# A change to a kernel

A Trainium2 kernel in raw Bass. Each change is traced through the code before it is run; then its result is given, and at the end why.

## The inputs

The reference program's inputs, by name, type and shape:

~~~text
x: float32 [16, 256, 256]
ctx_1024: float32 [16, 256, 256]
L0_attn_W_in: float32 [1024, 256]
L0_attn_b_in: float32 [1024]
L0_attn_conv_w: float32 [512, 1, 4]
L0_attn_conv_b: float32 [512]
L0_attn_W_ssm: float32 [32, 512]
L0_attn_b_ssm: float32 [32]
L0_attn_A: float32 [32, 32]
L0_attn_Bv: float32 [32]
L0_attn_Cv: float32 [32]
L0_attn_Dv: float32 [512]
L0_attn_W_out: float32 [256, 512]
L0_attn_b_out: float32 [256]
L0_xattn_Wq: float32 [256, 256]
L0_xattn_bq: float32 [256]
L0_xattn_Wk: float32 [256, 256]
L0_xattn_bk: float32 [256]
L0_xattn_Wv: float32 [256, 256]
L0_xattn_bv: float32 [256]
L0_xattn_Wo: float32 [256, 256]
L0_xattn_bo: float32 [256]
L0_ffn_Wr: float32 [256, 8]
L0_ffn_W1: float32 [8, 256, 1024]
L0_ffn_W2: float32 [8, 1024, 256]
~~~

## The kernel

This version passes the check below. Parts that the changes do not touch are left out, as marked.

~~~python
from contextlib import ExitStack
import concourse.bass as bass
from concourse import mybir
F32 = mybir.dt.float32
F32R = mybir.dt.float32r
BF16 = mybir.dt.bfloat16
I32 = mybir.dt.int32
U32 = mybir.dt.uint32
ALU = mybir.AluOpType
ACT = mybir.ActivationFunctionType
AX = mybir.AxisListType
P = 128
B, S, D = 16, 256, 256
H, NS, K = 512, 32, 4
NH, HD = 16, 16
E, CAP, F = 8, 640, 1024
NT = B * S
KD = D // P
# ... lines 19 to 26 left out
FAR = float(1 << 20)
ROW = D + 2
def need(eng, sem, value):
    if isinstance(value, int) and value <= 0:
        return
    eng.wait_ge(sem, value)
class Steps:
    def __init__(self, eng, sem, per_turn, turn):
        self.eng, self.sem, self.per_turn, self.turn, self.n = eng, sem, per_turn, turn, 0
    def done(self, instruction):
# ... lines 37 to 41 left out
def mixer_in(nc, T, PS, sem, c, dram):
    gated, s_all = c["gated"], c["s"]
# ... lines 44 to 52 left out
    xh = T("xh", [P, 2, MH, GT], F32)
    sgate = T("sgate", [P, MH, GT], F32)
    u = T("u", [P, Q4, NC, B], F32)
    a_rep = T("a_rep", [NS, 2, P], F32)
    a_tr = T("a_tr", [NS, 2, NS], F32)
    b_col = T("b_col", [P, 1], F32)
    pw = T("pw", [P, L, NS], F32)
    cw = T("cw", [P, S], F32)
    gw = T("gw", [P, L], F32)
    w_end = T("w_end", [P, Q4, 4, NS], F32)
    w_loc = T("w_loc", [P, Q4, NS], F32)
    w_lag = T("w_lag", [P, 4, 4, NS], F32)
    ends = T("ends", [P, 4, B], F32)
    ps_xh = PS("ps_xh", [P, 2, 512], F32)
    ps_gate = PS("ps_gate", [P, 2, 512], F32)
    ps_u = PS("ps_u", [P, 512], F32)
    ps_pow = PS("ps_pow", [P, 512], F32)
    ps_end = PS("ps_end", [P, 512], F32)
    ps_s = PS("ps_s", [P, 512], F32)
    w_here, x_here, a_here = sem("w_here"), [sem("x_even"), sem("x_odd")], sem("a_here")
    xh_mm, gate_mm, u_mm = sem("xh_mm"), sem("gate_mm"), sem("u_mm")
    pad_ready, conv_ready, xh_ready = sem("pad_ready"), sem("conv_ready"), sem("xh_ready")
    gate_ready, gated_done, u_ready = sem("gate_ready"), sem("gated_done"), sem("u_ready")
    pads_zero, conv_step = sem("pads_zero"), sem("conv_step")
    pow_mm, pow_copied, tables, zeroed = sem("pow_mm"), sem("pow_copied"), sem("tables"), sem("zeroed")
    end_mm, ends_ready, s_mm, s_ready = sem("end_mm"), sem("ends_ready"), sem("s_mm"), sem("s_ready")
    LEVELS = 8
    n_loads = 6
    with nc.Block() as block:
        @block.sync
        def _(sp):
# ... lines 84 to 96 left out
            sp.dma_start(bias_ssm[:], dram["b_ssm"]).then_inc(w_here, 16)
            def load_x(g, buf):
                sp.wait_ge(gate_mm, MH)
                sp.wait_ge(gate_mm, g * MH - MH)
                sp.dma_start(xt[:, buf], dram["x_t"][:, bass.ds(g * GT, GT)].rearrange("(k p) t -> p k t", p=P)
                             ).then_inc(x_here[buf], 16)
            with sp.Fori(1, NG // 2) as gg:
                load_x(gg * 2, 0)
                load_x(gg * 2 + 1, 1)
            for tile, source in c["loads"]:
                sp.dma_start(tile, source).then_inc(c["loaded"], 16)
            sp.wait_ge(c["blank_ready"], 2)
            sp.dma_start(dram["rows"].rearrange("(t p) r -> p t r", p=P),
                         c["blank"][:, None, :].to_broadcast([P, E * CAP // P, ROW])).then_inc(c["rows_blank"], 16)
        @block.gpsimd
        def _(pool):
            nc.gpsimd.memset(c["blank"][:, 0:D], 0.0).then_inc(c["blank_ready"], 1)
            nc.gpsimd.memset(c["blank"][:, D:ROW], FAR).then_inc(c["blank_ready"], 1)
            def gate_group(g, last):
                for m in range(MH):
                    pool.wait_ge(xh_ready, MH * g + m + 1)
                    pool.wait_ge(gate_ready, MH * g + m + 1)
                    nc.gpsimd.tensor_tensor(gated[:, m, bass.ds(g * GT, GT)], xh[:, last, m, :], sgate[:, m, :],
                                            ALU.mult).then_inc(gated_done, 1)
            with pool.Fori(0, NG // 2) as gg:
                for half in range(2):
                    gate_group(gg * 2 + half, half)
        @block.tensor
        def _(pe):
            pe.wait_ge(a_here, 80)
            for level in range(LEVELS):
# ... lines 128 to 131 left out
                pe.matmul(ps_pow[:, 0:n], a_rep[:, cur, :], cw[0:NS, 0:n], start=True, stop=True,
                          skip_group_check=True)
                if mats:
                    pe.matmul(ps_end[:, 0:n * NS], a_rep[:, cur, :],
                              pw[0:NS, 0:n, :].rearrange("p k n -> p (k n)"), start=True, stop=True,
                              skip_group_check=True)
                pe.matmul(ps_s[0:NS, 0:P], a_tr[:, cur, :], a_rep[:, cur, :], start=True, stop=True,
                          skip_group_check=True)
                pe.matmul(ps_s[0:NS, P:P + NS], a_rep[:, cur, 0:NS], a_tr[:, cur, :], start=True, stop=True,
                          skip_group_check=True).then_inc(pow_mm, 1)
# ... lines 142 to 178 left out
            for c4 in range(4):
                for q in range(Q4):
                    pe.matmul(ps_s[NS * c4:NS * (c4 + 1), 0:4 * B], w_loc[:, q, :], uc[:, q, c4],
                              start=(q == 0), stop=False, skip_group_check=True)
            pe.wait_ge(ends_ready, 1)
            for lag in range(4):
                mm = pe.matmul(ps_s[:, lag * B:4 * B], w_lag[:, lag].rearrange("p c n -> p (c n)"),
                               ends[:, 0:4 - lag, :].rearrange("p c b -> p (c b)"),
                               start=False, stop=(lag == 3), skip_group_check=True)
            mm.then_inc(s_mm, 1)
        @block.scalar
        def _(act):
            act.wait_ge(w_here, 16 * n_loads)
            act.wait_ge(pads_zero, 1)
            def silus(g, buf):
# ... lines 194 to 207 left out
                if not isinstance(g, int) or g >= 1:
# ... lines 209 to 215 left out
            def inject_out(g):
                act.wait_ge(u_mm, g + 1)
                src = ps_u[:].rearrange("p (b c q r) -> p r q c b", b=G, c=NC, q=Q4)
                for r in range(4):
                    rows = slice(NS * r, NS * (r + 1))
                    op = nc.scalar.activation(u[rows, :, :, bass.ds(g * G, G)], src[rows, r], ACT.Identity,
                                              bias=bias_ssm[rows, :])
# ... lines 223 to 230 left out
        def _(dve):
# ... lines 232 to 234 left out
            for level in range(LEVELS):
# ... lines 236 to 238 left out
                if n < S:
                    hi = min(2 * n, S)
                    last = nc.vector.tensor_copy(cw[:, n:hi], ps_pow[:, 0:hi - n])
# ... lines 242 to 251 left out
            for r in range(4):
                rows = slice(NS * r, NS * (r + 1))
                for q in range(Q4):
                    i = 4 * q + r
                    nc.vector.tensor_scalar(w_end[rows, q], pw[rows, L - 1 - i:L - i, :].to_broadcast([NS, 4, NS]),
                                            b_col[rows, 0:1], None, ALU.mult)
                    nc.vector.tensor_copy(w_loc[rows, q, i:L], gw[rows, 0:L - i])
                lags = w_lag[rows].rearrange("p a b n -> p (a b) n")
                last = nc.vector.tensor_copy(lags[:, r + 1:, 0:L],
                                             cw[rows, 1:1 + L * (L - 1 - r)].rearrange("p (l i) -> p l i", i=L))
            last.then_inc(tables, 1)
            def convolve(g):
                for m in range(MH):
# ... lines 265 to 269 left out
                    st.done(nc.vector.tensor_scalar(conv[:, b], xpad[:, b, :, 0:S], taps[:, m, 0:1],
                                                    bias_cv[:, m:m + 1], ALU.mult, ALU.add))
                    for k in range(1, K):
                        op = nc.vector.scalar_tensor_tensor(conv[:, b], xpad[:, b, :, k:k + S], taps[:, m, k:k + 1],
                                                            conv[:, b], ALU.mult, ALU.add)
                        if k < K - 1:
                            st.done(op)
# ... lines 277 to 282 left out
            for c4 in range(4):
                rows = slice(NS * c4, NS * (c4 + 1))
                last = nc.vector.tensor_copy(ends[rows], ps_end[rows, 0:NC * B].rearrange(
                    "p (cq c4 b) -> p c4 cq b", c4=4, b=B)[:, c4])
            last.then_inc(ends_ready, 1)
            dve.wait_ge(s_mm, 1)
            nc.vector.tensor_copy(s_all[:], ps_s[:, 0:4 * B].rearrange("p (c b) -> p c b", b=B)).then_inc(s_ready, 1)
            dve.wait_ge(s_ready, 1)
            dve.wait_ge(gated_done, MH * NG)
def attend(nc, T, PS, sem, c, dram):
    gated, s_all = c["gated"], c["s"]
    w, eye, ones, mask = c["w"], c["eye"], c["ones"], c["mask"]
    KT = S // P
    MR = 96
# ... lines 297 to 302 stand in the diff
    diag = T("diag", [P, 4, 64], F32)
    y = T("y", [P, MH, S], F32)
# ... lines 305 to 323 stand in the diff
    st3, mv3, ve3 = T("st3", [P, KT, 6], F32), T("mv3", [P, KT, 2], F32), T("ve3", [P, KT], F32)
    power = T("power", [P, KT], F32)
    lg, top, where = T("lg", [P, KT, E], F32), T("top", [P, KT, 8], F32), T("where", [P, KT, 8], U32)
    ntop, den, expert = T("ntop", [P, KT], F32), T("den", [P, KT], F32), T("expert", [P, KT], F32)
    el = T("el", [P, KT, E], F32)
    hot, carry = T("hot", [P, KT, E], BF16), T("carry", [P, E], BF16)
    tri, ones_b = T("tri", [P, P], BF16), T("ones_b", [P, P], BF16)
    sel, place = T("sel", [P, KT, E], F32), T("place", [P, KT], F32)
    over, slot0, slot = T("over", [P, KT], F32), T("slot0", [P, KT], F32), T("slot", [P, KT], F32)
# ... lines 333 to 336 left out
    ps_o = PS("ps_o", [P, 4, S], F32)
    ps_d = PS("ps_d", [P, 512], F32)
    ps_e = PS("ps_e", [P, 512], F32)
    hscr = c["hscr"]
    names = """setup_pool setup_dve setup_pe vo_row x_in0 x_in1 ctx_in0 ctx_in1 x_added
        sbc_mm k_mm v_mm wout_mm x1t_mm q_mm mt_mm diag_done y_done k_out q_out k_hi q_hi k_split q_split v_out r1_done var1_ready
        rstd1 x1_done x1_kept x1t_out m_out k_stored q_stored k_in00 k_in01 k_in10 k_in11 q_in00 q_in01 q_in10 q_in11
        m_in max_mm max_done att_mm exp_done pv_mm oraw_lo oraw_hi ot_mm on_done ont_mm ont_out oproj_mm r2_done
        var2_ready rstd2 x2_done x2t_mm x2t_out logit_mm lg_out top_out ntop_out sel_out place_out over_out den_done hot_ready cum_mm carry_ready
        var3_ready rstd3 dest_ready place_done pay_ready sent0 sent1 out_ready out_sent0 out_sent1
        d_step o_step r_step p_step stats1 stats2 stats3""".split()
# ... lines 348 to 361 left out
    def on(n, lag):
        return not isinstance(n, int) or 0 <= n - lag < B
    def use(j, per, parity):
        if isinstance(j, int):
# ... lines 366 to 369 left out
    def behind(n, h, slots):
        return (n - 2, h - slots, 2) if h >= slots else (n - 3, h - slots + NH, 3)
    with nc.Block() as block:
        @block.sync
        def _(sp):
# ... lines 375 to 385 left out
            def stack(j, p, lo):
                need(sp, s["att_mm"], (j - 2) * NH + HH * (lo + 1))
                heads = slice(HH * lo, HH * (lo + 1))
                for rows, src in ((slice(0, 32), slice(0, 32)), (slice(32, 48), slice(16, 32)),
                                  (slice(48, 64), slice(0, 16))):
                    sp.dma_start(kst[rows, p, heads, :].bitcast(F32), hscr[p, 0, lo][src]).then_inc(k_in[p][lo], 16)
                for rows in (slice(0, 32), slice(32, 64)):
                    sp.dma_start(qst[rows, p, heads, :].bitcast(F32), hscr[p, 1, lo]).then_inc(q_in[p][lo], 16)
            def store(j, p, which, split, stored):
                sp.wait_ge(split, j + 1)
                for m in range(KD):
                    sp.dma_start(hscr[p, which, m].rearrange("(c d) h t -> (d h) c t", c=2),
                                 half[:, :, m, :].bitcast(F32)).then_inc(stored, 16)
# ... lines 399 to 426 left out
            sp.wait_ge(s["y_done"], B)
            sp.dma_start(c["w1_raw"], dram["w1"][0:D, :].rearrange("(k p) f -> p k f", p=P)).then_inc(c["w1_in"], 16)
            sp.dma_start(c["w2_raw"], dram["w2"][0:F, :].rearrange("(k p) d -> p k d", p=P)).then_inc(c["w2_in"], 16)
# ... lines 430 to 432 left out
        def _(pool):
            nc.gpsimd.memset(power[:], -0.5).then_inc(s["setup_pool"], 1)
            pool.wait_ge(s["setup_pool"], 1)
            nc.gpsimd.memset(kst[64:P, :, :, :].bitcast(F32), 1.0).then_inc(s["setup_pool"], 1)
            pool.wait_ge(s["setup_pool"], 2)
            pool.wait_ge(c["rows_blank"], 16)
            def residual(j, p):
                pool.wait_ge(x_in[p], use(j, 16, p))
                own = Steps(pool, s["p_step"], 1, j)
                need(pool, s["r1_done"], j)
                own.done(nc.gpsimd.tensor_tensor(c["x2b"][:], xres[:],
                                                c["b_out"][:, None, :].to_broadcast([P, KT, D]), ALU.add))
# ... lines 445 to 451 stand in the diff
                if on(n, 0):
                    pool.wait_ge(s["var1_ready"], n + 1)
                    nc.gpsimd.tensor_tensor(ve1[:], ve1[:], power[:], ALU.pow).then_inc(s["rstd1"], 1)
                if on(n, 0):
                    pool.wait_ge(s["x1_done"], n + 1)
                    if isinstance(n, int) and n == 0:
                        pool.wait_ge(s["vo_row"], 1)
                    nc.gpsimd.tensor_tensor(gated[:, 0:KT, bass.ds(n * S, S)], x1[:],
                                            c["b_o"][:, None, :].to_broadcast([P, KT, D]), ALU.add
                                            ).then_inc(s["x1_kept"], 1)
                    split_lo(n, s["k_hi"], s["k_split"])
                if on(n, 4):
# ... lines 464 to 468 left out
                    for t in range(KT):
                        op = nc.gpsimd.tensor_scalar(c["twice"][:, p, t, :], pay[:, p, t, 0:D], mv3[:, t, 0:1],
                                                     ve3[:, t:t + 1], ALU.subtract, ALU.mult)
# ... lines 472 to 474 left out
                if on(n, 4):
# ... lines 476 to 478 left out
                    for t in range(KT):
                        nc.gpsimd.indirect_dma_start(
                            out=dram["rows"], out_offset=bass.IndirectOffsetOnAxis(ap=dest[:, p, t:t + 1], axis=0),
                            in_=pay[:, p, t, :], in_offset=None, bounds_check=E * CAP - 1, oob_is_err=False,
# ... lines 483 to 493 left out
        def _(pe):
# ... lines 495 to 506 left out
            def keys(j, p, m):
# ... lines 508 to 510 left out
                for k in range(KD):
                    mm = pe.matmul(ps_d[:, m * S:(m + 1) * S], w["k"][:, k, m * P:(m + 1) * P], ctx[:, p, k, :],
                                   start=(k == 0), stop=(k == KD - 1), skip_group_check=True)
                if m == KD - 1:
                    mm.then_inc(s["k_mm"], 1)
            def values(j, p, t, dense):
                if t == 0 and dense is not None:
                    pe.wait_ge(s["q_out"], dense + 1)
                for k in range(KD):
                    mm = pe.matmul(ps_d[:, t * D:(t + 1) * D], ctx[:, p, k, t * P:(t + 1) * P], w["v"][:, k, :],
                                   start=(k == 0), stop=(k == KD - 1), skip_group_check=True)
                if t == KT - 1:
                    mm.then_inc(s["v_mm"], 1)
            def mixer_out(j, t):
                if t == 0:
                    pe.wait_ge(s["y_done"], j + 1)
                for m in range(MH):
                    mm = pe.matmul(ps_d[:, t * D:(t + 1) * D], y[:, m, t * P:(t + 1) * P], w["out"][:, m, :],
                                   start=(m == 0), stop=(m == MH - 1), skip_group_check=True)
                if t == KT - 1:
                    mm.then_inc(s["wout_mm"], 1)
            def turn(ps, src, done):
# ... lines 533 to 535 left out
                mm.then_inc(done, 1)
            def queries(j, m):
                if m == 0:
                    pe.wait_ge(s["x1t_out"], j + 1)
                for k in range(KD):
                    mm = pe.matmul(ps_d[:, m * S:(m + 1) * S], w["q"][:, k, m * P:(m + 1) * P], x1t[:, k, :],
                                   start=(k == 0), stop=(k == KD - 1), skip_group_check=True)
                if m == KD - 1:
                    mm.then_inc(s["q_mm"], 1)
            def maxima_rows(j, p):
                pe.wait_ge(s["max_done"], NH * j + NH)
                for t in range(KT):
                    mm = pe.transpose(ps_m[0:NH, p, 0, t * P:(t + 1) * P], nmax[:, p, t, :], eye[:])
                mm.then_inc(s["mt_mm"], 1)
            def scores(j, p, h):
                if h % HH == 0:
                    pe.wait_ge(q_in[p][h // HH], use(j, QIN, p))
                    pe.wait_ge(k_in[p][h // HH], use(j, KIN, p))
                if h == 2:
                    need(pe, s["m_out"], j)
                else:
                    need(pe, s["max_done"], NH * j + (h if h == 1 else h - 1))
                for t in range(KT):
                    mm = pe.matmul(ps_m[:, (h + (h > 0) + p) % 2, t, :], qst[0:MR, p, h, t * P:(t + 1) * P],
                                   kst[0:MR, p, h, :], start=True, stop=True, skip_group_check=True)
                mm.then_inc(s["max_mm"], 1)
            def scores_t(j, p, h):
                if h == 0:
                    pe.wait_ge(s["m_in"], j * 16 + 16)
                need(pe, s["exp_done"], NH * j + h - 1)
                for t in range(KT):
# ... lines 567 to 583 stand in the diff
                    pe.wait_ge(s["oraw_hi"], j + 1)
                    need(pe, s["place_done"], j)
                else:
                    pe.wait_ge(s["on_done"], 2 * j + 1)
                for g in range(4):
                    mm = pe.transpose(ps_e[:, g * P:(g + 1) * P], oraw[:, g, t * P:(t + 1) * P], eye[:])
                mm.then_inc(s["ot_mm"], 1)
            def project_out(j, t):
                if t == 0:
                    pe.wait_ge(s["ont_out"], j + 1)
                for k in range(KD):
                    mm = pe.matmul(ps_e[:, t * D:(t + 1) * D], ont[:, k, t * P:(t + 1) * P], w["o"][:, k, :],
                                   start=(k == 0), stop=(k == KD - 1), skip_group_check=True)
                if t == KT - 1:
                    mm.then_inc(s["oproj_mm"], 1)
            def router(j):
                pe.wait_ge(s["x2t_out"], j + 1)
                for t in range(KT):
                    for k in range(KD):
                        mm = pe.matmul(ps_e[:, t * E:(t + 1) * E], x2t[:, k, t * P:(t + 1) * P], w["r"][:, k, :],
                                       start=(k == 0), stop=(k == KD - 1), skip_group_check=True)
                mm.then_inc(s["logit_mm"], 1)
            def count(j):
                pe.wait_ge(s["hot_ready"], j + 1)
                need(pe, s["carry_ready"], j)
                for t in range(KT):
                    here = ps_e[:, t * E:(t + 1) * E]
                    pe.matmul(here, tri[:], hot[:, t, :], start=True, stop=False, skip_group_check=True)
                    if t:
                        pe.matmul(here, ones_b[:], hot[:, 0, :], start=False, stop=False, skip_group_check=True)
                    mm = pe.matmul(here, ones_b[:], carry[:], start=False, stop=True, skip_group_check=True)
                mm.then_inc(s["cum_mm"], 1)
            def step(n, p):
                q = 1 - p
                for h in range(NH):
# ... lines 619 to 622 left out
                    j, head, lag = behind(n, h, AL)
                    if on(n, lag):
                        scores_t(j, p if lag == 2 else q, head)
# ... lines 626 to 643 left out
                        sums_by_query(n - 3, (h - 7) // 2)
                    if h == 11 and on(n, 3):
                        pe.wait_ge(s["on_done"], 2 * (n - 3) + 2)
                        turn(ps_e, onrm, s["ont_mm"])
                    if h in (12, 13) and on(n, 3):
                        project_out(n - 3, h - 12)
                    if h == 1 and on(n, 4):
                        pe.wait_ge(s["x2_done"], n - 3)
                        turn(ps_e, pay[:, p], s["x2t_mm"])
# ... lines 653 to 660 stand in the diff
            act.wait_ge(c["loaded"], 16 * len(c["loads"]))
            def add_bias(bias, out):
                for m in range(KD):
                    op = nc.scalar.activation(kq[:, m, :], ps_d[:, m * S:(m + 1) * S], ACT.Identity,
                                              bias=bias[:, m:m + 1])
                op.then_inc(out, 1)
# ... lines 667 to 675 stand in the diff
                               ).then_inc(done, 1)
            def step(n, p):
                q = 1 - p
                for h in range(NH):
                    if h == 1 and on(n, 2):
                        act.wait_ge(s["mt_mm"], n - 1)
                        need(act, s["m_in"], 16 * (n - 2))
                        nc.scalar.copy(mrow[:], ps_m[0:NH, p, 0, :]).then_inc(s["m_out"], 1)
                    if h == 4 and on(n, 0):
# ... lines 685 to 699 left out
                    if h == 6 and on(n, 0):
                        act.wait_ge(s["x1t_mm"], n + 1)
                        nc.scalar.copy(x1t[:].rearrange("p k t -> p (k t)"), ps_d[:]).then_inc(s["x1t_out"], 1)
                    if h == WL and on(n, 3):
                        sums_out(n - 3, 1, s["oraw_hi"])
                    if h == 8 and on(n, 0):
                        act.wait_ge(s["q_mm"], n + 1)
                        act.wait_ge(s["k_split"], n + 1)
                        if isinstance(n, int) and n == 0:
                            act.wait_ge(s["setup_dve"], 7)
# ... lines 710 to 731 stand in the diff
        @block.vector
        def _(dve):
            nc.vector.memset(vals[:, :, :, :, HD:VW], 1.0).then_inc(s["setup_dve"], 1)
            nc.vector.memset(carry[:], 0.0).then_inc(s["setup_dve"], 1)
            nc.vector.memset(qst[64:P, :, :, :].bitcast(F32), 0.0).then_inc(s["setup_dve"], 1)
            dve.wait_ge(c["loaded"], 16 * len(c["loads"]))
            nc.vector.tensor_scalar(w["q"][:], w["q"][:], SCALE, None, ALU.mult).then_inc(s["setup_dve"], 1)
            nc.vector.tensor_scalar(bq[:], c["b_q"][:], SCALE, None, ALU.mult).then_inc(s["setup_dve"], 1)
            nc.vector.tensor_copy(tri[:], c["tri"][:]).then_inc(s["setup_dve"], 1)
# ... lines 741 to 746 left out
            def stats(st, src, stats_done):
                for t in range(KT):
                    op = nc.vector.bn_stats(st[:, t, :], src[:, t, 0:D])
                op.then_inc(stats_done, 1)
            def mean_var(chain, st, mv, stats_done, batch):
# ... lines 752 to 755 left out
                chain.done(op)
            def step(n, p):
# ... lines 758 to 762 left out
                for h in range(NH):
                    if on(n, 1):
                        dve.wait_ge(s["max_mm"], NH * (n - 1) + h + 1)
                        nc.vector.tensor_reduce(nmax[:, q, :, h], ps_m[:, (h + (h > 0) + q) % 2], AX.X, ALU.max,
                                                negate=True).then_inc(s["max_done"], 1)
                    if h == 0 and on(n, 0):
                        dve.wait_ge(s["wout_mm"], n + 1)
                        dve.wait_ge(s["x_added"], n + 1)
                        nc.vector.tensor_tensor(r1[:].rearrange("p t d -> p (t d)"), ps_d[:],
                                                c["x2b"][:].rearrange("p t d -> p (t d)"), ALU.add
                                                ).then_inc(s["r1_done"], 1)
                    if h == 0 and on(n, 4):
                        dve.wait_ge(s["rstd2"], i + 1)
# ... lines 776 to 782 stand in the diff
                    if h == 0 and on(n, 0):
                        dve.wait_ge(s["r1_done"], n + 1)
                        stats(st1, r1, s["stats1"])
                    if h == 1 and on(n, 0):
                        mean_var(dc, st1, mv1, s["stats1"], n)
                        nc.vector.tensor_scalar(ve1[:], mv1[:, :, 1], EPS, None, ALU.add).then_inc(s["var1_ready"], 1)
                    if h == 2 and on(n, 4):
                        dve.wait_ge(s["x2_done"], i + 1)
                        need(dve, s["out_ready"], i)
                        stats(st3, pay[:, p], s["stats3"])
                    if h == 3 and on(n, 0):
                        dve.wait_ge(s["rstd1"], n + 1)
                        need(dve, s["x1_kept"], n)
                        for t in range(KT):
                            op = nc.vector.tensor_scalar(x1[:, t, :], r1[:, t, :], mv1[:, t, 0:1], ve1[:, t:t + 1],
                                                         ALU.subtract, ALU.mult)
# ... lines 799 to 803 left out
                    if h == 3 and on(n, 4):
                        dve.wait_ge(s["logit_mm"], i + 1)
                        nc.vector.tensor_copy(lg[:].rearrange("p t e -> p (t e)"), ps_e[:, 0:KT * E]).then_inc(s["lg_out"], 1)
# ... lines 807 to 811 left out
                    if h == 4 and on(n, 4):
# ... lines 813 to 816 left out
                        rc.done(op)
                        rc.done(nc.vector.tensor_copy(expert[:], where[:, :, 0]))
# ... lines 819 to 821 left out
                        rc.done(nc.vector.tensor_scalar(slot0[:], expert[:], float(CAP), -1.0, ALU.mult, ALU.add))
                    if h == 6 and on(n, 4):
                        dve.wait_ge(s["cum_mm"], n - 3)
                        nc.vector.tensor_tensor(sel[:].rearrange("p t e -> p (t e)"), ps_e[:, 0:KT * E],
# ... lines 826 to 832 left out
                    if h == 8 and on(n, 4):
                        dve.wait_ge(s["place_out"], n - 3)
                        nc.vector.tensor_scalar(over[:], place[:], float(CAP), FAR, ALU.is_gt, ALU.mult)
                        nc.vector.tensor_tensor(slot[:], slot0[:], place[:], ALU.add).then_inc(s["over_out"], 1)
                        dve.wait_ge(s["den_done"], n - 3)
                        nc.vector.reciprocal(pay[:, p, :, D + 1], den[:]).then_inc(s["pay_ready"], 1)
# ... lines 839 to 841 left out
                    if h in (8, 10) and on(n, 3):
                        t = (h - 8) // 2
                        dve.wait_ge(s["ot_mm"], 2 * j + t + 1)
                        if t == 0:
                            need(dve, s["ont_mm"], j)
                        o4 = ps_e[:].rearrange("p (h w) -> p h w", w=VW)
                        oc.done(nc.vector.reciprocal(rec[:], o4[:, :, HD]))
                        nc.vector.tensor_tensor(onrm[:, t].rearrange("p (h d) -> p h d", d=HD), o4[:, :, 0:HD],
                                                rec[:, :, None].to_broadcast([P, NH, HD]), ALU.mult
                                                ).then_inc(s["on_done"], 1)
# ... lines 852 to 861 stand in the diff
                    if h == 11 and on(n, -1):
                        need(dve, s["sbc_mm"], n + 1)
                        nc.vector.tensor_tensor(diag[:], s_all[:, :, bass.ds(n + 1, 1)].to_broadcast([P, 4, 64]),
                                                mask[:, None, :].to_broadcast([P, 4, 64]), ALU.mult
                                                ).then_inc(s["diag_done"], 1)
                    if h == 13 and on(n, -1):
                        dve.wait_ge(s["sbc_mm"], n + 2)
                        for m in range(MH):
                            op = nc.vector.scalar_tensor_tensor(y[:, m, :], ps_d[:, 0:S], c["d_col"][:, m:m + 1],
                                                                gated[:, m, bass.ds((n + 1) * S, S)], ALU.add, ALU.mult)
                        op.then_inc(s["y_done"], 1)
            run(dve, step)
            dve.wait_ge(s["carry_ready"], B)
def experts(nc, T, PS, sem, c, dram):
    eye = c["eye"]
    TS = CAP // P
    FT = F // P
    HC = CAP // 2
    HI, LO = 0, 1
    PARTS = ((HI, HI), (HI, LO), (LO, HI))
    gated = c["gated"]
# ... lines 883 to 889 stand in the diff
    hid = T("hid", [P, 2, FT, CAP], F32R)
    st, mv, ve = T("st4", [P, TS, 6], F32), T("mv4", [P, TS, 2], F32), T("ve4", [P, TS], F32)
    power = T("power4", [P, TS], F32)
    token = T("token", [P, 2, TS], I32)
    ps_t = PS("ps_t", [P, 2, 512], F32)
    ps_h = PS("ps_h", [P, 2, 2, 512], F32)
    ps_y = PS("ps_y", [P, 2, 512], F32)
    names = """rows_in0 rows_in1 turn_mm turn_hi turn_lo hid_mm hid_hi hid_lo w1_hi w1_lo w2_hi w2_lo out_mm res_done
        var_ready rstd new_done sent0 sent1 step3 token_done setup3 stats_done""".split()
# ... lines 899 to 901 left out
    TURNS = (TS + 1) // 2
    def use(e, per, parity):
        if isinstance(e, int):
            return (e // 2 + 1) * per
        return e * (per // 2) + (per if parity == 0 else per // 2)
    def run(eng, step):
        step(0, 0)
        step(1, 1)
        with eng.Fori(1, E // 2 - 1) as i:
            step(i * 2, 0)
            step(i * 2 + 1, 1)
        step(E - 2, 0)
        step(E - 1, 1, last=True)
    def flat(x):
        return x.rearrange("p a b -> p (a b)")
    with nc.Block() as block:
        @block.sync
        def _(sp):
            def step(e, p, last=False):
                first = isinstance(e, int) and e == 0
                if not first:
                    sp.wait_ge(s["setup3"], 1)
                    sp.wait_ge(s["w1_lo"], e)
                    sp.dma_start(w1_raw, dram["w1"][bass.ds(e * D, D), :].rearrange("(k p) f -> p k f", p=P)
# ... lines 926 to 928 left out
                    sp.dma_start(w2_raw, dram["w2"][bass.ds(e * F, F), :].rearrange("(k p) d -> p k d", p=P)
                                 ).then_inc(w2_in, 16)
                    sp.wait_ge(s["setup3"], 1)
                need(sp, s["res_done"], (e - 1) * TS)
                need(sp, s["token_done"], e - 1)
                sp.dma_start(rows[:, p], dram["rows"][bass.ds(e * CAP, CAP), :].rearrange("(t p) r -> p t r", p=P)
# ... lines 935 to 937 left out
        def _(pe):
            def turn_rows(e, p):
                pe.wait_ge(rows_in[p], use(e, 16, p))
                for i in range(TURNS):
                    need(pe, s["turn_lo"], e * TURNS + i - 1)
                    for t in range(2 * i, min(2 * i + 2, TS)):
                        for k in range(KD):
                            mm = pe.transpose(ps_t[:, (p * TURNS + i) % 2, (t % 2) * D + k * P:(t % 2) * D + (k + 1) * P],
                                              rows[:, p, t, k * P:(k + 1) * P], eye[:])
# ... lines 947 to 959 left out
            def down(e, p):
                pe.wait_ge(s["w2_lo"], e + 1)
                pe.wait_ge(s["hid_lo"], (e + 1) * FT)
                for t in range(TS):
                    need(pe, s["res_done"], e * TS + t - 1)
# ... lines 965 to 976 left out
        def turned(e, p, i):
            n = min(2, TS - 2 * i)
            src = ps_t[:, (p * TURNS + i) % 2, 0:n * D].rearrange("p (t k c) -> p t k c", t=n, k=KD)
            return src, [xt[:, part, p, :, 2 * i * P:(2 * i + n) * P].rearrange("p k (t c) -> p t k c", t=n)
                         for part in range(2)]
        @block.scalar
        def _(act):
            def x_hi(e, p):
                for i in range(TURNS):
# ... lines 986 to 988 left out
                    nc.scalar.copy(dst[HI], src).then_inc(s["turn_hi"], 1)
            def w1_hi(e, p):
                act.wait_ge(w1_in, 16 * e + 16)
                need(act, s["hid_mm"], (e - 1) * FT)
                nc.scalar.copy(flat(w1[HI][:, p]), flat(w1_raw)).then_inc(s["w1_hi"], 1)
            def w2_hi(e, p):
                act.wait_ge(w2_in, 16 * e + 16)
                need(act, s["out_mm"], (e - 1) * TS)
                nc.scalar.copy(flat(w2[HI][:, p]), flat(w2_raw)).then_inc(s["w2_hi"], 1)
# ... lines 998 to 1000 left out
            def step(e, p, last=False):
                for f in range(FT):
                    act.wait_ge(s["hid_mm"], e * FT + f + 1)
                    need(act, s["out_mm"], e * TS)
# ... lines 1005 to 1012 left out
        def _(dve):
            def x_lo(e, p):
                for i in range(TURNS):
                    dve.wait_ge(s["turn_hi"], e * TURNS + i + 1)
                    src, dst = turned(e, p, i)
                    nc.vector.tensor_tensor(dst[LO], src, dst[HI].bitcast(F32), ALU.subtract).then_inc(s["turn_lo"], 1)
            def w1_lo(e, p):
                dve.wait_ge(s["w1_hi"], e + 1)
                nc.vector.tensor_tensor(flat(w1[LO][:, p]), flat(w1_raw), flat(w1[HI][:, p]).bitcast(F32),
                                        ALU.subtract).then_inc(s["w1_lo"], 1)
            def mean_var(e, p):
# ... lines 1024 to 1026 left out
                for t in range(TS):
                    op = nc.vector.bn_aggr(mv[:, t, :], st[:, t, :])
                chain.done(op)
                need(dve, sent[p], use(e, 16 * TS, p) - 16 * TS)
                nc.vector.tensor_copy(token[:, p, :], rows[:, p, :, D]).then_inc(s["token_done"], 1)
                nc.vector.tensor_scalar(ve[:], mv[:, :, 1], EPS, None, ALU.add).then_inc(s["var_ready"], 1)
            def norm(e, p, t):
                if t == 0:
                    dve.wait_ge(s["rstd"], e + 1)
                op = nc.vector.tensor_scalar(new[:, p, t, :], res[:, t, :], mv[:, t, 0:1], ve[:, t:t + 1],
                                             ALU.subtract, ALU.mult)
                if t == TS - 1:
# ... lines 1039 to 1041 left out
            def step(e, p, last=False):
                before = not isinstance(e, int) or e > 0
                for f in range(FT):
                    dve.wait_ge(s["hid_hi"], e * FT + f + 1)
                    nc.vector.scalar_tensor_tensor(
                        hid[:, LO, f, :].rearrange("p (c n) -> p c n", c=2), ps_h[:, f % 2, :, 0:HC], 0.0,
                        hid[:, HI, f, :].rearrange("p (c n) -> p c n", c=2).bitcast(F32), ALU.max, ALU.subtract
                    ).then_inc(s["hid_lo"], 1)
                    if f == 0 and before:
                        mean_var(e - 1, 1 - p)
                    if 1 < f < 2 + TS and before:
# ... lines 1053 to 1055 left out
                for t in range(TS):
                    dve.wait_ge(s["out_mm"], e * TS + t + 1)
                    nc.vector.scalar_tensor_tensor(res[:, t, :], ps_y[:, (p + t) % 2, 0:D], rows[:, p, t, D + 1:D + 2],
                                                   rows[:, p, t, 0:D], ALU.mult, ALU.add).then_inc(s["res_done"], 1)
                    dve.wait_ge(s["res_done"], e * TS + t + 1)
                    op = nc.vector.bn_stats(st[:, t, :], res[:, t, :])
                    if t == TS - 1:
# ... lines 1063 to 1066 left out
            mean_var(E - 1, 1)
            for t in range(TS):
                norm(E - 1, 1, t)
        @block.gpsimd
        def _(pool):
            nc.gpsimd.memset(power[:], -0.5).then_inc(s["setup3"], 1)
            pool.wait_ge(s["setup3"], 1)
            def w2_lo(e, p):
                pool.wait_ge(s["w2_hi"], e + 1)
                nc.gpsimd.tensor_tensor(flat(w2[LO][:, p]), flat(w2_raw), flat(w2[HI][:, p]).bitcast(F32),
                                        ALU.subtract).then_inc(s["w2_lo"], 1)
            w2_lo(0, 0)
            def send(e, p):
# ... lines 1080 to 1084 left out
                for t in range(TS):
                    nc.gpsimd.indirect_dma_start(
                        out=dram["out"], out_offset=bass.IndirectOffsetOnAxis(ap=token[:, p, t:t + 1], axis=0),
                        in_=new[:, p, t, :], in_offset=None, bounds_check=NT - 1, oob_is_err=False,
                    ).then_inc(sent[p], 16)
            def step(e, p, last=False):
                if not isinstance(e, int) or e > 0:
# ... lines 1092 to 1095 left out
            send(E - 1, 1)
            pool.wait_ge(sent[0], E // 2 * TS * 16)
            pool.wait_ge(sent[1], E // 2 * TS * 16)
def decoder(nc, dram):
    with ExitStack() as whole:
        def keep(name, shape, dt):
            return whole.enter_context(nc.sbuf_tensor(name, shape, dt))
        def sem(name):
            return whole.enter_context(nc.semaphore(name))
        dram["rows"] = nc.dram_tensor("rows_dram", (E * CAP, ROW), F32, kind="Internal").ap()
# ... lines 1106 to 1113 stand in the diff
                return first_two.enter_context(nc.sbuf_tensor(name, shape, dt))
            def load(name, shape, pattern=None, **kw):
                tile = hold(name + "_sb", shape)
                source = dram[name] if pattern is None else dram[name].rearrange(pattern, **kw)
                c["loads"].append((tile[:], source))
                return tile
            c["s"] = hold("s_all", [P, 4, B])
            c["blank"] = hold("blank", [P, ROW])
            c["hscr"] = nc.dram_tensor("halves_dram", (2, 2, KD, 2 * HD, P // HD, S), F32, kind="Internal").ap()
            for n in "qkvo":
                c["w"][n] = load("w_" + n, [P, KD, D], "(k p) n -> p k n", p=P)
            c["w"]["out"] = load("w_out", [P, MH, D], "(k p) n -> p k n", p=P)
            c["w"]["r"] = load("w_r", [P, KD, E], "(k p) n -> p k n", p=P)
            c["bv_rep"] = load("bv_rep", [P, KD, P], "(k p) n -> p k n", p=P)
            for n, width in (("ones", P), ("mask", 64), ("tri", P), ("kinds", E), ("tokens", NT // P),
                             ("b_out", D), ("b_o", D), ("d_col", MH), ("b_k", KD), ("b_q", KD)):
# ... lines 1130 to 1136 stand in the diff
                        return own.enter_context(nc.sbuf_tensor(name, shape, dt))
                    def bank(name, shape, dt):
                        return own.enter_context(nc.psum_tensor(name, shape, dt))
                    def flag(name):
                        return own.enter_context(nc.semaphore(name))
                    for name, shape in before.items():
                        c[name] = tile(name, shape, F32)
                    part(nc, tile, bank, flag, c, dram)
        with ExitStack() as own:
# ... lines 1146 to 1152 left out
def laid_out(inputs):
# ... lines 1154 to 1161 left out
    arrays = {
        "x": a("x").reshape(NT, D), "x_t": a("x").reshape(NT, D).T, "ctx_t": a("ctx_1024").reshape(NT, D).T,
# ... lines 1164 to 1172 left out
        "w_r": a(ffn + "Wr"), "w1": a(ffn + "W1").reshape(E * D, F), "w2": a(ffn + "W2").reshape(E * F, D),
# ... lines 1174 to 1183 left out
    arrays["kinds"] = np.tile(np.arange(E, dtype=one), (P, 1))
    arrays["tokens"] = np.arange(NT, dtype=one).reshape(NT // P, P).T
# ... lines 1186 to 1190 left out
def kernel(**inputs):
# ... lines 1192 to 1197 left out
    for name, v in laid_out(inputs).items():
        arrays["in_" + name] = v
        dram[name] = nc.dram_tensor("in_" + name, v.shape, _mybir.dt.from_np(v.dtype), kind="ExternalInput").ap()
    dram["out"] = nc.dram_tensor("out_rows", (NT, D), _mybir.dt.from_np(_np.dtype("float32")), kind="ExternalOutput").ap()
# ... lines 1202 to 1204 left out
~~~

## The check

Each version is built for the chip and then run in the instruction-level simulator with its race detector on. The run must end, and the outputs must be finite and agree with the reference within bounds. A version can fail by a data race, a semaphore race, a deadlock, NaN or inf, wrong values, a read of memory that it has not written, or a refusal by the build. The simulator fills memory that was never written with NaN and refuses most reads of bytes that still belong to an earlier tile.

## Change 1, to the kernel above

~~~diff
--- before.py
+++ after.py
@@ -297,6 +297,8 @@
     HH = NH // 2
     VW = 2 * HD
     AL, WL = 3, 5
+    PV = 4
+    NG4 = NH // PV
     SCALE = HD ** -0.5
     xres = T("xres", [P, KT, D], F32)
     ctx = T("ctx", [P, 2, KD, S], F32)
@@ -305,19 +307,16 @@
     r1 = T("r1", [P, KT, D], F32)
     x1 = T("x1", [P, KT, D], F32)
     x1t = T("x1t", [P, KD, S], F32)
-    kq = T("kq", [P, KD, S], F32)
     half = T("half", [P, 2, KD, S], F32R)
     qst = T("qst", [P, 2, NH, S], F32R)
     kst = T("kst", [P, 2, NH, S], F32R)
     vals = T("vals", [P, 2, KT, NH, VW], F32)
     nmax = T("nmax", [P, 2, KT, NH], F32)
     mrow = T("mrow", [NH, S], F32R)
-    pt = T("pt", [P, 2, KT, S], F32)
+    pt = T("pt", [P, 2 * PV, KT, S], F32)
     oraw = T("oraw", [P, 4, S], F32)
     rec = T("rec", [P, NH], F32)
-    onrm = T("onrm", [P, KT, D], F32)
-    ont = T("ont", [P, KD, S], F32)
-    x2t = T("x2t", [P, KD, S], F32)
+    kq, onrm, ont, x2t, r2 = (gated[:, 2:4, i * S:(i + 1) * S] for i in range(5))
     pay = T("pay", [P, 2, KT, ROW], F32)
     st1, mv1, ve1 = T("st1", [P, KT, 6], F32), T("mv1", [P, KT, 2], F32), T("ve1", [P, KT], F32)
     st2, mv2, ve2 = T("st2", [P, KT, 6], F32), T("mv2", [P, KT, 2], F32), T("ve2", [P, KT], F32)
@@ -445,7 +444,7 @@
                 nc.gpsimd.tensor_tensor(c["x2b"][:], c["x2b"][:], xres[:], ALU.add).then_inc(s["x_added"], 1)
             def split_lo(j, hi, done):
                 pool.wait_ge(hi, j + 1)
-                nc.gpsimd.tensor_tensor(half[:, 1], kq[:], half[:, 0].bitcast(F32), ALU.subtract).then_inc(done, 1)
+                nc.gpsimd.tensor_tensor(half[:, 1], kq, half[:, 0].bitcast(F32), ALU.subtract).then_inc(done, 1)
             residual(0, 0)
             def step(n, p):
                 q = 1 - p
@@ -567,17 +566,18 @@
                     mm = pe.matmul(ps_a[:, h % 2, t, :], kst[:, p, h, t * P:(t + 1) * P], qst[:, p, h, :],
                                    start=True, stop=True, skip_group_check=True)
                 mm.then_inc(s["att_mm"], 1)
-            def weigh(j, p, h):
-                pe.wait_ge(s["exp_done"], NH * j + h + 1)
-                if h == 0:
+            def weigh(j, p, g):
+                pe.wait_ge(s["exp_done"], NH * j + PV * (g + 1))
+                if g == 0:
                     pe.wait_ge(s["v_out"], j + 1)
                     need(pe, s["oraw_lo"], j)
-                if h == HH:
+                if g == NG4 // 2:
                     need(pe, s["oraw_hi"], j)
                 for t in range(KT):
-                    mm = pe.matmul(ps_o[VW * (h % 4):VW * (h % 4 + 1), h // 4, :], vals[:, p, t, h, :],
-                                   pt[:, h % 2, t, :],
-                                   start=(t == 0), stop=(t == KT - 1), skip_group_check=True)
+                    for i in range(PV):
+                        h = PV * g + i
+                        mm = pe.matmul(ps_o[VW * i:VW * (i + 1), g, :], vals[:, p, t, h, :], pt[:, h % (2 * PV), t, :],
+                                       start=(t == 0), stop=(t == KT - 1), skip_group_check=True)
                 mm.then_inc(s["pv_mm"], 1)
             def sums_by_query(j, t):
                 if t == 0:
@@ -653,8 +653,8 @@
                     if h == 2 and on(n, 4):
                         router(n - 4)
                     j, head, lag = behind(n, h, WL)
-                    if on(n, lag):
-                        weigh(j, p if lag == 2 else q, head)
+                    if head % PV == PV - 1 and on(n, lag):
+                        weigh(j, p if lag == 2 else q, head // PV)
             run(pe, step)
         @block.scalar
         def _(act):
@@ -667,9 +667,9 @@
             def split_hi(j, out, hi, stored, before):
                 act.wait_ge(out, j + 1)
                 need(act, stored, before)
-                nc.scalar.copy(half[:, 0], kq[:]).then_inc(hi, 1)
+                nc.scalar.copy(half[:, 0], kq).then_inc(hi, 1)
             def sums_out(j, half_of, done):
-                act.wait_ge(s["pv_mm"], NH * j + HH * (half_of + 1))
+                act.wait_ge(s["pv_mm"], NG4 * j + NG4 // 2 * (half_of + 1))
                 need(act, s["ot_mm"], 2 * j)
                 two = slice(2 * half_of, 2 * half_of + 2)
                 nc.scalar.copy(oraw[:, two].rearrange("p g t -> p (g t)"), ps_o[:, two].rearrange("p g t -> p (g t)")
@@ -710,22 +710,22 @@
                         add_bias(bq, s["q_out"])
                     if h == 12 and on(n, 3):
                         act.wait_ge(s["ont_mm"], n - 2)
-                        nc.scalar.copy(ont[:].rearrange("p k t -> p (k t)"), ps_e[:]).then_inc(s["ont_out"], 1)
+                        nc.scalar.copy(ont, ps_e[:].rearrange("p (k t) -> p k t", k=KD)).then_inc(s["ont_out"], 1)
                     if h == 11 and on(n, 1):
                         act.wait_ge(s["v_mm"], n)
-                        need(act, s["pv_mm"], NH * (n - 2))
+                        need(act, s["pv_mm"], NG4 * (n - 2))
                         nc.scalar.copy(vals[:, q, :, :, 0:HD], ps_d[:].rearrange("p (t h d) -> p t h d", t=KT, h=NH)
                                        ).then_inc(s["v_out"], 1)
                     if h == WL + HH and on(n, 2):
                         sums_out(n - 2, 0, s["oraw_lo"])
                     if h == 2 and on(n, 4):
                         act.wait_ge(s["x2t_mm"], n - 3)
-                        nc.scalar.copy(x2t[:].rearrange("p k t -> p (k t)"), ps_e[:]).then_inc(s["x2t_out"], 1)
+                        nc.scalar.copy(x2t, ps_e[:].rearrange("p (k t) -> p k t", k=KD)).then_inc(s["x2t_out"], 1)
                     j, head, lag = behind(n, h, AL)
                     if on(n, lag):
                         act.wait_ge(s["att_mm"], NH * j + head + 1)
-                        need(act, s["pv_mm"], NH * j + head - 1)
-                        nc.scalar.activation(pt[:, head % 2].rearrange("p t q -> p (t q)"),
+                        need(act, s["pv_mm"], NG4 * j + head // PV - 1)
+                        nc.scalar.activation(pt[:, head % (2 * PV)].rearrange("p t q -> p (t q)"),
                                              ps_a[:, head % 2].rearrange("p t q -> p (t q)"), ACT.Exp
                                              ).then_inc(s["exp_done"], 1)
             run(act, step)
@@ -776,7 +776,7 @@
                         need(dve, sent[p], use(i, 32, p) - 32)
                         need(dve, s["out_ready"], i - 1)
                         for t in range(KT):
-                            op = nc.vector.tensor_scalar(pay[:, p, t, 0:D], c["r2"][:, t, :], mv2[:, t, 0:1],
+                            op = nc.vector.tensor_scalar(pay[:, p, t, 0:D], r2[:, t, :], mv2[:, t, 0:1],
                                                          ve2[:, t:t + 1], ALU.subtract, ALU.mult)
                         op.then_inc(s["x2_done"], 1)
                         nc.vector.tensor_copy(pay[:, p, :, D], c["tokens"][:, bass.ds(i * KT, KT)])
@@ -852,10 +852,10 @@
                     if h == 14 and on(n, 3):
                         dve.wait_ge(s["oproj_mm"], j + 1)
                         dve.wait_ge(s["x1_kept"], j + 1)
-                        nc.vector.tensor_tensor(c["r2"][:], ps_e[:].rearrange("p (t d) -> p t d", t=KT),
+                        nc.vector.tensor_tensor(r2, ps_e[:].rearrange("p (t d) -> p t d", t=KT),
                                                 gated[:, 0:KT, bass.ds(j * S, S)], ALU.add).then_inc(s["r2_done"], 1)
                         dve.wait_ge(s["r2_done"], j + 1)
-                        stats(st2, c["r2"], s["stats2"])
+                        stats(st2, r2, s["stats2"])
                     if h == 15 and on(n, 3):
                         mean_var(oc, st2, mv2, s["stats2"], j)
                         nc.vector.tensor_scalar(ve2[:], mv2[:, :, 1], EPS, None, ALU.add).then_inc(s["var2_ready"], 1)
@@ -883,7 +883,7 @@
     w1_raw, w2_raw = c["w1_raw"], c["w2_raw"]
     res = gated[:, 0, 0:TS * D].rearrange("p (t d) -> p t d", t=TS)
     new = gated[:, 1, 0:2 * TS * D].rearrange("p (b t d) -> p b t d", b=2, t=TS)
-    rows = gated[:, 3, 0:2 * TS * ROW].rearrange("p (b t r) -> p b t r", b=2, t=TS)
+    rows = gated[:, 0, TS * D:TS * D + 2 * TS * ROW].rearrange("p (b t r) -> p b t r", b=2, t=TS)
     w1 = [T("w1_hi", [P, 2, KD, F], F32R), T("w1_lo", [P, 2, KD, F], F32R)]
     w2 = [T("w2_hi", [P, 2, FT, D], F32R), T("w2_lo", [P, 2, FT, D], F32R)]
     xt = T("xt3", [P, 2, 2, KD, CAP], F32R)
@@ -1106,8 +1106,8 @@
         c = {"eye": keep("eye", [P, P], F32), "w": {}}
         c["loads"] = [(c["eye"][:], dram["eye"])]
         c["gated"] = keep("gated", [P, MH, NT], F32)
-        c["w1_raw"] = c["gated"][:, 2, 0:NT // 2].rearrange("p (k f) -> p k f", k=KD)
-        c["w2_raw"] = c["gated"][:, 2, NT // 2:NT].rearrange("p (k d) -> p k d", d=D)
+        c["w1_raw"] = c["gated"][:, 2, NT // 2:NT].rearrange("p (k f) -> p k f", k=KD)
+        c["w2_raw"] = c["gated"][:, 3, NT // 2:NT].rearrange("p (k d) -> p k d", d=D)
         c["w1_in"], c["w2_in"] = sem("w1_in"), sem("w2_in")
         with ExitStack() as first_two:
             def hold(name, shape, dt=F32):
@@ -1130,7 +1130,7 @@
                 c[n] = load(n, [P, width])
             for n in ("loaded", "blank_ready", "rows_blank"):
                 c[n] = sem(n)
-            for part, before in ((mixer_in, {}), (attend, {"x2b": [P, S // P, D], "r2": [P, S // P, D],
+            for part, before in ((mixer_in, {}), (attend, {"x2b": [P, S // P, D],
                                                           "twice": [P, 2, S // P, D]})):
                 with ExitStack() as own:
                     def tile(name, shape, dt):
~~~

### Trace

1. Hunks in order.
- Constants: `PV = 4`, so `NG4 = 4`.
- Tiles: `pt` goes from 2 to 8 slots. `kq, onrm, ont, x2t, r2` become windows `gated[:, 2:4, i*S:(i+1)*S]` for i = 0..4.
- `split_lo` and `split_hi` use `kq` as a view.
- `weigh` takes four heads at once, so `pv_mm` counts 4 per batch instead of 16.
- The PE step calls `weigh` when `head % PV == PV - 1`.
- ACT: new `pv_mm` thresholds in `sums_out`, the `vals` copy and the exp. The copies to `ont` and `x2t` become 3-D.
- DVE uses the local `r2`.
- Experts: `rows` moves to plane 0, behind `res`.
- Decoder: `w1_raw` and `w2_raw` move to the upper halves of planes 2 and 3, and the tile `r2` goes.

2. Does the SBUF hold it? `pt` grows from 4096 to 16384 bytes, and five 2048-byte tiles go: net +2048. The total is near the limit, so it is added up.
- `eye` and `gated`: 512 + 65536 = 66048.
- Held tiles: 256 + 1032 + 8192 + 4096 + 64 + 1024 + 512 + 256 + 512 + 32 + 128 + 1024 + 1024 + 16 + 8 + 8 = 18184.
- `x2b` and `twice`: 6144. Running total: 90376.
- Attend, `xres` through `half`: 2048 + 4096 + 1024 + 4096 + 3·2048 + 4096 = 21504.
- `qst` and `kst`: 65536. `vals` 8192, `nmax` 256, `mrow` 1024, `pt` 16384, `oraw` 4096, `rec` 64, `pay` 4128: 34144. Attend so far: 121184.
- Small tiles: 216 + 8 + 192 + 24 + 64 + 48 + 512 + 72 + 24 = 1160. Attend: 122344.
- Sum: 212720.

The Trainium skill's SBUF page gives 224 KiB less 16 KiB of scratch, that is 212992. This leaves 272 bytes. Lines 333 to 336 are left out; they must hold `dest`, `bq` and the banks `ps_m` and `ps_a`. By their use, `dest` is 2·KT words (16 bytes) and `bq` is 8 bytes. No printed line shows an overflow, though padding per tile could eat the margin and is not visible.

3. Does any window overwrite mixer output still to be read? `y` reads `gated[:, m, bass.ds((n + 1) * S, S)]` at step n, h == 13.
- `kq` covers columns 0..255, batch 0, read at step -1. The first write is `add_bias` for batch 0, after `k_mm`. `keys` shares `ps_d` with `mixer_out`, which holds `pe.wait_ge(s["y_done"], j + 1)`. The waits in lines 508 to 510 and the call place of `keys` are left out. The ACT code for batch n runs under `on(n, 0)`, one step after that y.
- `onrm` covers batch 1. Its y is at DVE step 0, and the first write is at DVE step 3, h = 8.
- `ont` covers batch 2. Its y is at step 1. The ACT write at step 3 waits for `ont_mm`, which follows `on_done` from DVE in step 3.
- `x2t` covers batch 3. Its y is at step 2. The ACT write at step 4 follows `x2_done` through `x2t_mm`.

4. `r2` is the close one. It covers batch 4, columns 1024..1279. The y of batch 4 runs at n = 3, h == 13, and the first `r2` write is n = 3, h == 14. Both are on DVE, with the `tensor_reduce` of h = 14 between them. The skill's DVE page says the next op does not start until the pipe empties, and its PSUM page that the queue is strict FIFO. This is a read before a write, not the read-after-write that the page warns of. Later y reads use columns from 1280 up, so the window stays free.

5. Do the windows meet the kept x1? `gated[:, 0:KT, ...]` is planes 0 and 1; the windows are planes 2 and 3. In `tensor_tensor(r2, ps_e, gated[:, 0:KT, ...])` the output and the input are in different planes, and only one input is PSUM.

6. Weights. `w1_raw` is plane 2, columns 2048..4095, and KD·F = 2048. `w2_raw` is plane 3, same columns, and FT·D = 2048. The windows end at 1280, so the early loads do not touch live `kq` or `r2`. All y reads are covered by `sp.wait_ge(s["y_done"], B)`.

7. Experts. `res` is plane 0, 0..1279. `rows` is 1280..1280 + 2·5·258 − 1 = 3859, below 4096. `new` is plane 1, 0..2559. They are disjoint, and the expert block begins after attend's block ends.

8. `weigh` in PSUM. `ps_o` has g = 0, 1 in one bank and g = 2, 3 in the next. For t = 0 four matmuls start, at partitions 0, 32, 64 and 96; for t = 1 four accumulate. Could the start of i = 1 clear the bits of i = 0? The skill's PSUM page limits the zero region to the bank times the written quadrants, and each i has its own quadrant. A start of g = 1 clears the bits of g = 0 in that quadrant only after g = 0 has finished. The column tiles share all rows, so the row-tile collision does not arise.

9. `pt` slots. Head x uses slot x % 8, last used by head x−8 in group x//4 − 2. That group's completion count is 4j + x//4 − 1, exactly the `need`. For j = 0, x = 8: wait 1, group 0 done. For j = 1, x = 0: wait 3, groups 0..2 of batch 0 done; slot 0 last held head 8, group 2. For x = 15: wait 4j + 2, group 1 with head 7. On the reading side, `exp_done >= 16j + 4(g+1)` covers all four heads, since ACT finishes in order.

10. Can the rarer `weigh` deadlock? Group g comes at PE slot 5 + 4g + 3: h = 8, 12, then 0 and 4 of the next step.
- Group 0 needs exps 0..3. `scores_t` has been issued through head 5, whose wait is for exp 16j + 4 only. Exps 0..3 need at most `pv_mm` 4j − 1, and all of batch j−1 was issued at h = 4.
- Exp 8 needs group 0. ACT does exp 8 at h = 11, and PE issues group 0 at h = 8.
- Group 3 at h = 4 needs exp 15, at ACT h = 2, which needs only group 1.

11. ACT reads. `sums_out(n-2, 0)` at h = 13 waits for 4j + 2; group 1 is issued at h = 12. `sums_out(n-3, 1)` at h = 5 waits for 4j + 4; group 3 is issued at h = 4. While ACT reads g = 0, 1, PE can write only g = 2, 3, in another bank. Going back, group 0 needs `oraw_lo` >= j and group 2 needs `oraw_hi` >= j, so no bank is shared at once.

12. `vals[:, q]` for batch n−1 replaces batch n−3. `NG4 * (n - 2)` is the count after all of batch n−3; its last group is at h = 4 of step n, the copy at h = 11. For n = 1 the value is negative and `need` skips it.

13. Shapes and names. The 3-D copies have [P, 2, 256] on both sides. `turn` already took the view `pay[:, p]`. `c["r2"]` has no printed user left. The windows' bytes have a writer under each name before its reader, as before.

14. Weighing. Counts, slots, quadrants and windows all close. The riskiest new access is the write of `r2` over batch 4's gate columns, closed by DVE order between h == 13 and h == 14. What remains open is the 272-byte space margin, and the unseen wait ahead of the first `kq` write. The forecast is a pass, with a build refusal for space as the main alternative.

Verdict before the run: it passes the check (chance of passing: 84 in 100).

### Result

The version was refused by the build.

~~~text
AssertionError: ran out of SBUF while allocating tensor ones_b (dt.bfloat16[128, 128]); need 256B, have 96B (base=229248, top=229344)
  line 1202, in kernel: decoder(nc, dram)
  line 1144, in decoder: part(nc, tile, bank, flag, c, dram)
  line 329, in attend: tri, ones_b = T("tri", [P, P], BF16), T("ones_b", [P, P], BF16)
  line 1137, in tile: return own.enter_context(nc.sbuf_tensor(name, shape, dt))
~~~

## Trying a fix

The message says `ones_b` needs 256 bytes at base 229248, under top 229344: only 96 remain, 160 too few. `sel`, `place`, `over`, `slot0`, `slot` and any tiles in left-out lines follow. Step 2 left this margin open: its limit is 32 bytes above top, and its sum omits rounding. `pt = T("pt", [P, 2 * PV, KT, S], F32)` adds 12288 bytes; the five windowed tiles return 10240. The passing kernel fitted, so returning 2048 bytes bounds the whole need. `r1` and `x1` are 2048 bytes each; `r1` is last read by the operation writing `x1`, element by element. They can share memory, keeping all eight `pt` slots. The next sum at h == 0 must then wait for `x1_kept`; PE's transpose precedes `mixer_out` on `ps_d`, hence `wout_mm`.

~~~diff
--- before.py
+++ after.py
@@ -305,6 +305,5 @@
     diag = T("diag", [P, 4, 64], F32)
     y = T("y", [P, MH, S], F32)
-    r1 = T("r1", [P, KT, D], F32)
-    x1 = T("x1", [P, KT, D], F32)
+    r1 = x1 = T("x1", [P, KT, D], F32)
     x1t = T("x1t", [P, KD, S], F32)
     half = T("half", [P, 2, KD, S], F32R)
@@ -769,4 +768,5 @@
                         dve.wait_ge(s["wout_mm"], n + 1)
                         dve.wait_ge(s["x_added"], n + 1)
+                        need(dve, s["x1_kept"], n)
                         nc.vector.tensor_tensor(r1[:].rearrange("p t d -> p (t d)"), ps_d[:],
                                                 c["x2b"][:].rearrange("p t d -> p (t d)"), ALU.add
@@ -793,5 +793,4 @@
                     if h == 3 and on(n, 0):
                         dve.wait_ge(s["rstd1"], n + 1)
-                        need(dve, s["x1_kept"], n)
                         for t in range(KT):
                             op = nc.vector.tensor_scalar(x1[:, t, :], r1[:, t, :], mv1[:, t, 0:1], ve1[:, t:t + 1],
~~~

Space returns to at most the passing kernel's total, so attend's allocation should finish. The in-place normalisation uses identical source and destination elements after its statistics are complete. Moving the `x1_kept` wait to h == 0 should not deadlock: it asks for the previous batch, whose copy needs only that batch's `x1_done`. Risks are an unseen use of `r1` or `x1` in left-out lines, and a race in the new `gated` windows that the refusal hid. Neither seems likely. Chance of passing: 83 in 100.

The patched version failed with a data race.

~~~text
RaceCondition: Single-core race (core 0)
WRITE(gated) without proper synchronization with prior op READ(gated) which is DVE instruction #313, but this WRITE is only synchronized with DVE instructions through #309.
Prior Instruction I-5275 : DVE TensorScalarPtr out=[dt.float32@y_set+512:[[1024, 128], [1, 256]]] in=[dt.float32@ps_d_set:[[512, 128], [1, 256]], dt.float32@d_col_sb_set+2:[[4, 128], [1, 1]], dt.float32@gated_set+9216:[[16384, 128], [1, 256]]] op0=AluOpType.add reverse0=False op1=AluOpType.mult reverse1=False apply_transpose=False is_tensor_scalar_addr=False is_scalar_tensor_tensor=True is_tensor_tensor_scan=False negate_second_output=False 
[cut]
~~~

### A second try, on top of the first

The first try cured the space fault; the build now ends and a race it hid shows. The message is cut and does not name the writing instruction. The read is DVE #313, a `y` operation at gated offset 9216: 2 * 4096 + 1024, plane 2, batch 4. The only printed writer of those columns is `r2`, window 4 of the change. At n = 3 the h == 13 block reads batch 4 and h == 14 writes `r2`; neither `oproj_mm`, `x1_kept` nor `max_mm` covers those reads, and the DVE is synchronised only through #309. Step 4 took queue order as enough; the check does not. A wait for `y_done` at n + 2 supplies it while `y` is produced. `onrm`, the other DVE-written window, already gets this through `mixer_out` and `wout_mm`.

~~~diff
--- before.py
+++ after.py
@@ -851,4 +851,6 @@
                     if h == 14 and on(n, 3):
                         dve.wait_ge(s["oproj_mm"], j + 1)
+                        if on(n, -1):
+                            dve.wait_ge(s["y_done"], n + 2)
                         dve.wait_ge(s["x1_kept"], j + 1)
                         nc.vector.tensor_tensor(r2, ps_e[:].rearrange("p (t d) -> p t d", t=KT),
~~~

At step n, h == 13 raises `y_done` to n + 2, so the new wait is met by an increment already issued on the same engine and cannot deadlock. It covers both plane 2 and plane 3 of batch 4 before `r2` is written. In the last steps `on(n, -1)` skips it, when batch 4 is long consumed. Windows 0 to 2 were first written before this point in the schedule; `x2t` and the moved expert windows remain untested. Chance of passing: 88 in 100.

The patched version passed the check.

The runs confirm both faults and the last patch passed, but not on a chip. No run tested the `r1`/`x1` sharing or the moved `x1_kept` wait alone. The `y_done` wait cures the race but adds more order than needed: only n = 3 needs it. "the only printed writer" is false: `gate_group` in `mixer_in` writes `gated` too. "needs only that batch's `x1_done`" omits `vo_row` for batch 0 and the waits ahead of the copy in Pool's queue, some of them in left-out lines. The transpose's place before `mixer_out` was guessed from left-out lines.

## Why change 1 failed

The build refuses a tile that would pass the top of the space; that top comes from the message. Before the change the base at `ones_b` would be 2048 lower, leaving 2144 bytes, which protected the kernel. The second fault's rule comes from the race report and the last run; the report as cut does not name the writer, and that it is the `r2` write on the DVE is inferred from the code and borne out by the patch that passed. The check's rule for two compute instructions is that a write needs a synchronised path from the earlier read, even on one engine. Before the change `r2` was a tile of its own, so no `y` read touched it.

On a chip. The build refuses this version, so no program exists and nothing reaches a chip.

The trace in hindsight. Step 2 had the right suspicion and correct raw sums, then closed with "This leaves 272 bytes" and "No printed line shows an overflow". It assumed tiles cost only their raw size, though it named padding itself.

Many printed tiles are tiny: `ve1`, `power`, `ntop`, `den`, `expert`, `place`, `over`, `slot0` and `slot` hold 8 bytes each. With each rounded up to 32, the printed tiles before `ones_b` take 212736 bytes and those from `ones_b` on take 448. That is 213184 in all, already 192 above the step's limit, where the raw sum was 212720. Step 14 then ranked the margin below a pass.

Step 4 is weak too. It leans on the drain, but the DVE page says that a next op that is not held starts earlier. The waits between the `y` read and the first `r2` write are on semaphores that the `y` instructions do not raise. The run of the first patch showed that the race detector objects. The patched version waits on `y_done` there. Step 14 repeats the fault of step 4 when it calls the `r2` write "closed by DVE order" and leaves it out of what remains open.

To carry over. When a change enlarges an on-chip buffer and the raw total lands within a few hundred bytes of the limit, add the total again with each tile rounded up to 32 bytes. Many 8-byte tiles can use up such a margin. When a tile becomes a window on live memory, look for a wait between the last old read and the first new write, even on one engine.
